# A change to a kernel

A Trainium2 kernel in raw Bass for eight cores. Each change is traced through the code before it is run; then its result is given, and at the end why.

## The inputs

From the reference program:

~~~python
kernel_name = 'mk_seq_postln_d1_jaxref_1024_0634b2'
def setup_inputs(seed: int = 0):
    np.random.seed(seed)
    _w = jnp.asarray
    def _L0_attn_setup():
        import jax, jax.numpy as jnp
        import numpy as np
        B, S, E, H, D = (2, 2048, 1024, 16, 64)
        key = jax.random.key(seed)
        ks = jax.random.split(key, 9)
        sc = 0.02
        return {'x': jax.random.normal(ks[0], (B, S, E), dtype=jnp.float32), 'Wq': jax.random.normal(ks[1], (H, E, D), dtype=jnp.float32) * sc, 'bq': jax.random.normal(ks[2], (H, D), dtype=jnp.float32) * sc, 'Wk': jax.random.normal(ks[3], (H, E, D), dtype=jnp.float32) * sc, 'bk': jax.random.normal(ks[4], (H, D), dtype=jnp.float32) * sc, 'Wv': jax.random.normal(ks[5], (H, E, D), dtype=jnp.float32) * sc, 'bv': jax.random.normal(ks[6], (H, D), dtype=jnp.float32) * sc, 'Wo': jax.random.normal(ks[7], (E, E), dtype=jnp.float32) * sc, 'bo': jax.random.normal(ks[8], (E,), dtype=jnp.float32) * sc}
    _L0_attn_in = _L0_attn_setup()
    def _L0_ffn_setup():
        import jax, jax.numpy as jnp
        import numpy as np
        DIM = 1024
        HIDDEN = 3072
        SCALE = 1.0 / 127.0
        def _dequant(w_int, dtype):
            return w_int.astype(dtype) * jnp.asarray(SCALE, dtype)
        key = jax.random.key(seed)
        k_x, k_g, k_u, k_d = jax.random.split(key, 4)
        x = jax.random.normal(k_x, (4, 2048, DIM), dtype=jnp.float32)
        w_gate = jax.random.randint(k_g, (HIDDEN, DIM), -127, 128, dtype=jnp.int32)
        w_up = jax.random.randint(k_u, (HIDDEN, DIM), -127, 128, dtype=jnp.int32)
        w_down = jax.random.randint(k_d, (DIM, HIDDEN), -127, 128, dtype=jnp.int32)
        return {'x': x, 'w_gate': w_gate, 'w_up': w_up, 'w_down': w_down}
    _L0_ffn_in = _L0_ffn_setup()
    _d = {
        "L0_attn_x": _L0_attn_in["x"],
        "L0_attn_Wq": _L0_attn_in["Wq"],
        "L0_attn_bq": _L0_attn_in["bq"],
        "L0_attn_Wk": _L0_attn_in["Wk"],
        "L0_attn_bk": _L0_attn_in["bk"],
        "L0_attn_Wv": _L0_attn_in["Wv"],
        "L0_attn_bv": _L0_attn_in["bv"],
        "L0_attn_Wo": _L0_attn_in["Wo"],
        "L0_attn_bo": _L0_attn_in["bo"],
        "L0_ffn_w_gate": _L0_ffn_in["w_gate"],
        "L0_ffn_w_up": _L0_ffn_in["w_up"],
        "L0_ffn_w_down": _L0_ffn_in["w_down"],
    }
    _x0 = _d["L0_attn_x"]
    _d["L0_attn_x"] = jax.random.normal(jax.random.fold_in(jax.random.key(seed), 1), (4, 4096, 1024), dtype=_x0.dtype)
    del _x0
    return _d
~~~

## The kernel

This version passes the check below.

~~~python
import numpy as np
import ml_dtypes
from contextlib import ExitStack
import concourse.bass as bass
import concourse.mybir as mybir
from concourse.bass_utils import run_bass_kernel_spmd
F32 = mybir.dt.float32
BF16 = mybir.dt.bfloat16
I32 = mybir.dt.int32
AF = mybir.ActivationFunctionType
ALU = mybir.AluOpType
SEQ, EMB, NHEAD, DHEAD, HID = 4096, 1024, 16, 64, 3072
NPAIR, NEC, NHC = 8, 8, 24
NQ = 2048
NTC = SEQ // 128
SCALE = 0.125
FS2 = 1.0 / (127.0 * 127.0)
EPS = 1e-5
NSLOT = 12
LAG = 3
NY2 = 4
SBUF0 = 16512
KB = 1024
class Plan:
    def __init__(self):
        self.tiles = []
        self.blocks = []
        self.block_tiles = []
        self.units = []
        self.unit_no = {}
        self.pe = []
        self.act = []
        self.dve = []
        self.batches = []
        self.batch_of = {}
        self.masked = {}
        for p in range(NPAIR):
            for t in range(4):
                c = 8 * t
                own = [[(kc, 0, 512)] for kc in range(c + 1)]
                own += [[(c + 1, 0, 448), (c + 7, 448, 64)], [(c + 2, 0, 384), (c + 6, 384, 128)],
                        [(c + 3, 0, 320), (c + 5, 320, 192)], [(c + 4, 0, 256)]]
                first = len(self.tiles)
                for i, pieces in enumerate(own):
                    if i >= c:
                        self.masked[len(self.tiles)] = len(self.masked)
                    self.tiles.append((p, t, pieces, sum(x[2] for x in pieces), i))
                self.blocks.append((p, t))
                self.block_tiles.append(range(first, len(self.tiles)))
        for b, own in enumerate(self.block_tiles):
            for i in range(0, len(own) - 1, 4):
                group = list(own[i:i + 4] if i < len(own) - 5 else own[i:])
                self.batch_of.update(dict.fromkeys(group, len(self.batches)))
                self.batches.append((b, group))
        self._first_units()
        self._attention()
        self._network()
    def _first_units(self):
        for i in range(8):
            self._unit('K', 0, i)
            self._unit('V', 0, 2 * i)
            self._unit('V', 0, 2 * i + 1)
            if i % 2:
                self._unit('Q', 0, i // 2)
            if 1 <= i <= 4:
                self._unit('V', 1, i - 1)
    def _attention(self):
        n = len(self.tiles)
        units = self._beside()
        norms = {}
        sums, parts = [], []
        nxt = 0
        def unit(g, *u):
            if u[0] != 'B':
                while parts:
                    self.dve.append(('B', parts.pop(0)))
            self._unit(*u)
            if u[0] == 'W' and u[2] == 1:
                norms.setdefault(g, []).append(u[1])
        def batch():
            b, group = self.batches[nxt]
            self.pe.append(('PV', nxt))
            if group[-1] == self.block_tiles[b][-1]:
                self.dve.append(('D', b))
                sums.append(b)
        def invert():
            b = sums.pop(0)
            self.pe.append(('U', self._new('B', b)))
            parts.extend((b, i) for i in range(3))
        for g in range(0, n, 2):
            for m in (g, g + 1):
                self.pe.append(('S', m))
                self.act.append(('X', m))
            self.act.extend(('R', qt) for qt in norms.get(g - 2, ()))
            for m in (g - 2, g - 1):
                if m in self.masked:
                    self.dve.append(('M', m))
            if parts:
                self.dve.append(('B', parts.pop(0)))
            self.dve.extend(('N', qt) for qt in norms.get(g - 4, ()))
            if nxt < len(self.batches) and self.batches[nxt][1][-1] <= g + 1 - LAG:
                batch()
                nxt += 1
                continue
            if sums:
                invert()
            for _ in range(3):
                if units and units[0][0] < g + 2:
                    unit(g, *units.pop(0)[1])
        assert not units, units
        for m in (n - 2, n - 1):
            self.dve.append(('M', m))
        self.act.extend(('R', qt) for qt in norms.get(n - 2, ()))
        for m in (n - 4, n - 2):
            self.dve.extend(('N', qt) for qt in norms.get(m, ()))
        while sums:
            invert()
        unit(n, 'W', 8, 0)
        unit(n, 'W', 8, 1)
        unit(n, 'T', 7)
        while nxt < len(self.batches):
            batch()
            nxt += 1
        invert()
        self.dve.extend(('B', x) for x in parts)
    def _beside(self):
        def kq(p):
            return [('K', p, 0), ('K', p, 1), ('Q', p, 0), ('K', p, 2), ('K', p, 3), ('Q', p, 1),
                    ('K', p, 4), ('K', p, 5), ('Q', p, 2), ('K', p, 6), ('K', p, 7), ('Q', p, 3)]
        def v(g, first, last):
            return [('V', g, i) for i in range(first, last)]
        def rows(qts):
            out = []
            for qt in qts:
                out += [('W', qt, 0), ('W', qt, 1)]
                if qt:
                    out.append(('T', qt - 1))
            return out
        beside = [(0, 66, kq(1) + v(1, 4, 10)), (66, 134, v(1, 10, 16) + kq(2)),
                  (134, 202, kq(3) + v(2, 0, 6)), (202, 270, v(2, 6, 12) + kq(4)),
                  (270, 338, v(2, 12, 16) + kq(5) + v(3, 0, 2)), (338, 406, v(3, 2, 8) + kq(6)),
                  (406, 438, v(3, 8, 16)), (438, 474, kq(7)[:9]), (474, 490, kq(7)[9:]),
                  (494, 540, rows(range(8)))]
        out = []
        for first, last, units in beside:
            out += [(first + (last - first) / len(units) * i, u) for i, u in enumerate(units)]
        return out
    def _network(self):
        def waves(*ws):
            for w in ws:
                self.pe.append(('G', w))
                self.act.append(('G', w))
                self.dve.append(('H', w))
        waves(0, 1, 2)
        self.act.append(('R', 8))
        self.dve.append(('N', 8))
        for qt in range(9, 16):
            self._unit('W', qt, 0)
            self._unit('W', qt, 1)
            self.act.append(('R', qt))
            waves(2 * qt - 15)
            self.dve.append(('N', qt))
            self._unit('T', qt - 1)
            waves(2 * qt - 14)
        waves(17)
        self._unit('T', 15)
        waves(18)
        waves(*range(19, 48))
        for half in range(2):
            if half:
                waves(*range(48, 96))
            for qt in range(8 * half, 8 * half + 8):
                self._unit('Y', qt, 0)
                if qt % 8:
                    self.dve.append(('N', 16 + qt - 1))
                self._unit('Y', qt, 1)
                self.act.append(('R', 16 + qt))
            self.dve.append(('N', 16 + qt))
    def _new(self, *unit):
        self.unit_no[unit] = len(self.units)
        self.units.append(unit)
        return self.unit_no[unit]
    def _unit(self, *unit):
        u = self._new(*unit)
        self.pe.append(('U', u))
        self.dve.append(('E', u))
    def done(self, *unit):
        return self.unit_no[unit] + 1
def build():
    nc = bass.Bass("TRN2", target_bir_lowering=False)
    es = ExitStack()
    d = {}
    for name, shape, dt in [
        ('x', (8, 128, NEC, 512), F32), ('xq', (NQ, EMB), F32),
        ('wq', (NPAIR, 128, NEC, 128), F32), ('wk', (NPAIR, 128, NEC, 128), F32),
        ('wv', (4, 128, NEC, 256), F32), ('wo', (128, NPAIR, EMB), F32),
        ('bq', (128, NPAIR), F32), ('bk', (128, NPAIR), F32),
        ('bo', (128, EMB), F32), ('bv', (128, EMB), F32),
        ('wg', (NHC, 128, NEC, 128), I32), ('wu', (NHC, 128, NEC, 128), I32),
        ('wd', (128, NHC, EMB), I32),
        ('mk', (128, 64), BF16), ('ident', (128, 128), BF16),
        ('ones_col', (128, 32), BF16), ('pick', (128, 128), BF16),
    ]:
        d[name] = nc.dram_tensor(name, list(shape), dt, kind="ExternalInput").ap()
    y = nc.dram_tensor('y', [NQ, EMB], F32, kind="ExternalOutput").ap()
    es.enter_context(nc.sbuf_tensor('arena', [128, 207 * KB], mybir.dt.uint8))
    def place(name, kb, shape, dt):
        return nc.alloc_sbuf_tensor_at(name, list(shape), dt, offset=SBUF0 + int(kb * KB))
    o_allT = place('o_allT', 0, [128, NPAIR, NQ], BF16)
    x1T = place('x1T', 0, [128, NEC, NQ], BF16)
    xT = place('xT', 32, [128, NEC, SEQ], BF16)
    x1 = place('x1', 32, [128, 16, EMB], BF16)
    y2 = place('y2', 64, [128, NY2, EMB], F32)
    wgb = place('wgb', 80, [128, 4, NEC, 128], BF16)
    wub = place('wub', 88, [128, 4, NEC, 128], BF16)
    V2 = place('V2', 96, [128, 2, NTC, 256], BF16)
    wo_sb = place('wo_sb', 96, [128, NPAIR, EMB], BF16)
    hT = place('hT', 96, [128, NHC, 1024], BF16)
    K2T = place('K2T', 128, [128, 2, SEQ], BF16)
    y1 = place('y1', 128, [128, 2, EMB], F32)
    Q2T = place('Q2T', 144, [128, 2, NQ], BF16)
    wd_sb = place('wd_sb', 144, [128, NHC, EMB], BF16)
    wq_sb = place('wq_sb', 152, [128, 2, NEC, 128], BF16)
    wk_sb = place('wk_sb', 156, [128, 2, NEC, 128], BF16)
    wv_sb = place('wv_sb', 160, [128, 2, NEC, 256], BF16)
    xq_sb = place('xq_sb', 160, [128, 2, EMB], F32)
    PT = place('PT', 168, [128, NSLOT, 2, 512], BF16)
    o_sb = place('o_sb', 192, [128, 512], F32)
    rb_sb = place('rb_sb', 194, [128, 512], F32)
    den_sb = place('den_sb', 196, [128, 512], BF16)
    zeros = place('zeros', 197, [128, 512], BF16)
    bv_sb = place('bv_sb', 198, [128, EMB], F32)
    gs = place('gs', 198, [128, 2, 512], BF16)
    bo_sb = place('bo_sb', 202, [128, EMB], F32)
    pick_sb = place('pick_sb', 206, [128, 128], BF16)
    ident = place('ident_sb', 206.25, [128, 128], BF16)
    mask_sb = place('mask_sb', 206.5, [128, 64], BF16)
    onescol = place('onescol', 206.625, [128, 32], BF16)
    bq_sb = place('bq_sb', 206.6875, [128, NPAIR], F32)
    bk_sb = place('bk_sb', 206.71875, [128, NPAIR], F32)
    eps_sb = place('eps_sb', 206.75, [128, 1], F32)
    st = place('st', 206.78125, [128, 2, 2, 6], F32)
    mv = place('mv', 206.875, [128, 2, 2], F32)
    ln_sb = place('ln_sb', 206.90625, [128, 2, 1], F32)
    rs = place('rs', 206.9375, [128, 2, 1], F32)
    ps_s = [es.enter_context(nc.psum_tensor(f'ps_s{i}', [128, 2, 512], F32)) for i in range(2)]
    ps_u = [es.enter_context(nc.psum_tensor(f'ps_u{i}', [128, 512], F32)) for i in range(2)]
    ps_o = es.enter_context(nc.psum_tensor('ps_o', [128, 512], F32))
    ps_den = es.enter_context(nc.psum_tensor('ps_den', [128, 512], F32))
    def own(ec, qt):
        return xT[:, ec, qt * 1024:(qt + 1) * 1024].rearrange("p (c k) -> p c k", k=128)[:, :, 0:64]
    def hslot(hc):
        return (hc + 8) % NHC
    plan = Plan()
    ntile = len(plan.tiles)
    def sem(name):
        return es.enter_context(nc.semaphore(name))
    sem_const = sem('sem_const')
    sem_bo = sem('sem_bo')
    sem_zero = sem('sem_zero')
    sem_xin = [sem(f'sem_xin{i}') for i in range(8)]
    sem_wk = [sem(f'sem_wk{i}') for i in range(2)]
    sem_wq = [sem(f'sem_wq{i}') for i in range(2)]
    sem_wv = [sem(f'sem_wv{i}') for i in range(2)]
    sem_wo = sem('sem_wo')
    sem_wgu = [sem(f'sem_wgu{i}') for i in range(4)]
    sem_wd = sem('sem_wd')
    sem_xq = [sem(f'sem_xq{i}') for i in range(2)]
    sem_unit = sem('sem_unit')
    sem_ev = sem('sem_ev')
    sem_s = sem('sem_s')
    sem_exp = sem('sem_exp')
    sem_mask = sem('sem_mask')
    sem_pv = sem('sem_pv')
    sem_den = sem('sem_den')
    sem_o = sem('sem_o')
    sem_rb = sem('sem_rb')
    sem_on = sem('sem_on')
    sem_xqb = sem('sem_xqb')
    sem_bn = sem('sem_bn')
    sem_mv = sem('sem_mv')
    sem_ln = sem('sem_ln')
    sem_rs = sem('sem_rs')
    sem_n = sem('sem_n')
    sem_g = sem('sem_g')
    sem_u = sem('sem_u')
    sem_silu = sem('sem_silu')
    sem_h = sem('sem_h')
    sem_y = [sem(f'sem_y{i}') for i in range(NY2)]
    consts = [('bq', bq_sb), ('bk', bk_sb), ('bv', bv_sb), ('mk', mask_sb), ('pick', pick_sb),
              ('ones_col', onescol), ('ident', ident)]
    with nc.Block() as block:
        @block.sync
        def _(sp):
            for name, dst in consts:
                sp.dma_start(dst[:], d[name]).then_inc(sem_const, 16)
            sp.wait_ge(sem_xin[7], 16)
            sp.dma_start(bo_sb[:], d['bo']).then_inc(sem_bo, 16)
            for qt in range(16):
                if qt < 2:
                    sp.wait_ge(sem_unit, plan.done('V', 3, 15))
                else:
                    sp.wait_ge(sem_ev, plan.done('W', qt - 2, 1))
                sp.dma_start(xq_sb[:, qt % 2], d['xq'][qt * 128:(qt + 1) * 128]).then_inc(
                    sem_xq[qt % 2], 16)
            for j in range(16):
                sp.wait_ge(sem_n, 16 + j + 1)
                sp.dma_start(y[j * 128:(j + 1) * 128], y2[:, j % NY2]).then_inc(sem_y[j % NY2], 16)
            for i in range(NY2):
                sp.wait_ge(sem_y[i], 16 * (16 // NY2))
        @block.gpsimd
        def _(pool):
            def load_qk(p):
                if p >= 2:
                    pool.wait_ge(sem_unit, plan.done('K', p - 2, 7))
                    pool.wait_ge(sem_unit, plan.done('Q', p - 2, 3))
                pool.dma_start(wk_sb[:, p % 2], d['wk'][p]).then_inc(sem_wk[p % 2], 16)
                pool.dma_start(wq_sb[:, p % 2], d['wq'][p]).then_inc(sem_wq[p % 2], 16)
            def load_v(g):
                if g >= 2:
                    pool.wait_ge(sem_unit, plan.done('V', g - 2, 15))
                pool.dma_start(wv_sb[:, g % 2], d['wv'][g]).then_inc(sem_wv[g % 2], 16)
            def load_x(b):
                pool.dma_start(xT[:, :, b * 512:(b + 1) * 512], d['x'][b]).then_inc(sem_xin[b], 16)
            def add_bias(qt):
                pool.wait_ge(sem_xq[qt % 2], 16 * (qt // 2 + 1))
                pool.tensor_add(xq_sb[:, qt % 2], xq_sb[:, qt % 2], bo_sb[:]).then_inc(sem_xqb, 1)
            def load_gu(i):
                if i >= 4:
                    pool.wait_ge(sem_u, 2 * (i - 3))
                hc = i % NHC
                pool.dma_start(wgb[:, i % 4], d['wg'][hc]).then_inc(sem_wgu[i % 4], 16)
                pool.dma_start(wub[:, i % 4], d['wu'][hc]).then_inc(sem_wgu[i % 4], 16)
            pool.memset(zeros[:], 0.0).then_inc(sem_zero, 1)
            pool.memset(eps_sb[:], EPS).then_inc(sem_zero, 1)
            pool.dma_start(wk_sb[:, 0], d['wk'][0]).then_inc(sem_wk[0], 16)
            load_x(0)
            load_v(0)
            load_x(1)
            load_v(1)
            pool.dma_start(wq_sb[:, 0], d['wq'][0]).then_inc(sem_wq[0], 16)
            for b in range(2, 8):
                load_x(b)
            load_qk(1)
            load_v(2)
            load_qk(2)
            load_qk(3)
            load_v(3)
            for p in range(4, NPAIR):
                load_qk(p)
            pool.wait_ge(sem_pv, plan.batch_of[plan.block_tiles[4 * 5 + 3][-1]] + 1)
            pool.dma_start(wo_sb[:], d['wo']).then_inc(sem_wo, 16)
            pool.wait_ge(sem_bo, 16)
            add_bias(0)
            add_bias(1)
            pool.wait_ge(sem_unit, plan.done('K', 7, 7))
            pool.wait_ge(sem_unit, plan.done('Q', 7, 3))
            for i in range(4):
                load_gu(i)
            for qt in range(2, 10):
                add_bias(qt)
            for qt in range(10, 16):
                load_gu(qt - 6)
                add_bias(qt)
            pool.wait_ge(sem_pv, len(plan.batches))
            pool.wait_ge(sem_n, 16)
            for c in range(6):
                pool.dma_start(wd_sb[:, 4 * c:4 * c + 4],
                               d['wd'][:, 4 * c:4 * c + 4]).then_inc(sem_wd, 16)
                load_gu(10 + c)
            for i in range(16, 2 * NHC):
                load_gu(i)
        @block.tensor
        def _(pe):
            def project(unit, ps):
                kind, a, i = unit
                if kind == 'K':
                    pe.wait_ge(sem_wk[a % 2], 16 * (a // 2 + 1))
                    if a == 0:
                        pe.wait_ge(sem_xin[i], 16)
                    for ec in range(NEC):
                        inst = pe.matmul(ps[:], wk_sb[:, a % 2, ec, :],
                                         xT[:, ec, i * 512:(i + 1) * 512],
                                         start=(ec == 0), stop=(ec == NEC - 1))
                elif kind == 'Q':
                    pe.wait_ge(sem_wq[a % 2], 16 * (a // 2 + 1))
                    for ec in range(NEC):
                        inst = pe.matmul(ps[:].rearrange("p (c k) -> p c k", k=64),
                                         wq_sb[:, a % 2, ec, :], own(ec, i),
                                         start=(ec == 0), stop=(ec == NEC - 1))
                else:
                    pe.wait_ge(sem_wv[a % 2], 16 * (a // 2 + 1))
                    for h in range(2):
                        c = 2 * i + h
                        for ec in range(NEC):
                            inst = pe.matmul(ps[:, h * 256:(h + 1) * 256],
                                             xT[:, ec, c * 128:(c + 1) * 128],
                                             wv_sb[:, a % 2, ec, :],
                                             start=(ec == 0), stop=(ec == NEC - 1))
                return inst
            def rows_out(unit, ps):
                _, qt, half = unit
                pe.wait_ge(sem_wo, 16)
                pe.wait_ge(sem_on, 4 * 7 + qt // 4 + 1)
                for hdc in range(NPAIR):
                    inst = pe.matmul(ps[:], o_allT[:, hdc, qt * 128:(qt + 1) * 128],
                                     wo_sb[:, hdc, half * 512:(half + 1) * 512],
                                     start=(hdc == 0), stop=(hdc == NPAIR - 1))
                return inst
            def transposed(qt, ps):
                pe.wait_ge(sem_n, qt + 1)
                out = ps[:].bitcast(BF16).rearrange("p (e k) -> p e k", k=128)
                for ec in range(NEC):
                    inst = pe.transpose(out[:, ec, :], x1[:, qt, ec * 128:(ec + 1) * 128], ident[:])
                return inst
            def down(unit, ps):
                _, qt, half = unit
                if qt % 8 == 0 and half == 0:
                    pe.wait_ge(sem_h, 48 * (qt // 8 + 1))
                    pe.wait_ge(sem_wd, 16 * 6)
                for hc in range(NHC):
                    inst = pe.matmul(ps[:], hT[:, hslot(hc), (qt % 8) * 128:(qt % 8 + 1) * 128],
                                     wd_sb[:, hc, half * 512:(half + 1) * 512],
                                     start=(hc == 0), stop=(hc == NHC - 1))
                return inst
            def scores(g):
                p, t, pieces, _, place = plan.tiles[g]
                if place == 0:
                    pe.wait_ge(sem_ev, plan.done('K', p, 2 * t + 1))
                    pe.wait_ge(sem_ev, plan.done('Q', p, t))
                if g >= 2:
                    pe.wait_ge(sem_exp, g - 1)
                for kc, c0, n in pieces:
                    for h in range(2):
                        r = slice(64 * h, 64 * h + 64)
                        inst = pe.matmul(ps_s[g % 2][:, h, c0:c0 + n],
                                         K2T[r, p % 2, kc * 128:(kc + 1) * 128],
                                         Q2T[r, p % 2, (t + 1) * 512 - n:(t + 1) * 512],
                                         start=True, stop=True, tile_position=(64 * h, 0))
                inst.then_inc(sem_s, 1)
            def products(n):
                b, group = plan.batches[n]
                p, t = plan.blocks[b]
                last = plan.block_tiles[b][-1]
                if plan.tiles[group[0]][4] == 0:
                    pe.wait_ge(sem_ev, plan.done('V', p // 2, 4 * t + 3))
                    if b:
                        pe.wait_ge(sem_o, b)
                        pe.wait_ge(sem_den, b)
                for g in group:
                    if g in plan.masked:
                        pe.wait_ge(sem_mask, plan.masked[g] + 1)
                    else:
                        pe.wait_ge(sem_exp, g + 1)
                    for kc, c0, n in plan.tiles[g][2]:
                        for h in range(2):
                            v0 = (p % 2) * 128 + 64 * h
                            pe.matmul(ps_o[64 * h:64 * h + 64, 512 - n:512],
                                      V2[:, (p // 2) % 2, kc, v0:v0 + 64],
                                      PT[:, g % NSLOT, h, c0:c0 + n],
                                      start=(kc == 0), stop=(g == last),
                                      tile_position=(0, 64 * h), skip_group_check=True)
                for g in group:
                    place = plan.tiles[g][4]
                    for kc, c0, n in plan.tiles[g][2]:
                        for h in range(2):
                            r = 64 * h + 32 * (place % 2)
                            inst = pe.matmul(ps_den[r:r + 32, 512 - n:512], onescol[:],
                                             PT[:, g % NSLOT, h, c0:c0 + n],
                                             start=(place < 2 and n == 512), stop=(g == last),
                                             tile_position=(0, r), skip_group_check=True)
                    if t == 0 and place == 0:
                        for h in range(2):
                            r = 64 * h + 32
                            inst = pe.matmul(ps_den[r:r + 32, :], onescol[:], zeros[:],
                                             start=True, stop=False,
                                             tile_position=(0, r), skip_group_check=True)
                inst.then_inc(sem_pv, 1)
            def wave(w):
                i, half = w // 2, w % 2
                bank, hc = ps_s[w % 2], i % NHC
                q1 = (w // 48) * 1024 + half * 512
                if w < 2:
                    pe.wait_ge(sem_exp, ntile - 1 + w)
                if half == 0:
                    pe.wait_ge(sem_wgu[i % 4], 32 * (i // 4 + 1))
                if hc == 0:
                    pe.wait_ge(sem_ev, plan.done('T', q1 // 128 + 3))
                if w >= 2:
                    pe.wait_ge(sem_silu, w - 1)
                for ec in range(NEC):
                    inst = pe.matmul(bank[:, 0, :], wgb[:, i % 4, ec, :], x1T[:, ec, q1:q1 + 512],
                                     start=(ec == 0), stop=(ec == NEC - 1))
                inst.then_inc(sem_g, 1)
                if w >= 2:
                    pe.wait_ge(sem_h, w - 1)
                for ec in range(NEC):
                    inst = pe.matmul(bank[:, 1, :], wub[:, i % 4, ec, :], x1T[:, ec, q1:q1 + 512],
                                     start=(ec == 0), stop=(ec == NEC - 1))
                inst.then_inc(sem_u, 1)
            pe.wait_ge(sem_const, 16 * len(consts))
            pe.wait_ge(sem_zero, 2)
            for what, no in plan.pe:
                if what == 'U':
                    unit, ps = plan.units[no], ps_u[no % 2]
                    if no >= 2:
                        pe.wait_ge(sem_ev, no - 1)
                    if unit[0] == 'B':
                        pe.wait_ge(sem_den, unit[1] + 1)
                        inst = pe.matmul(ps[:], pick_sb[:], den_sb[:], start=True, stop=True)
                    elif unit[0] == 'W':
                        inst = rows_out(unit, ps)
                    elif unit[0] == 'T':
                        inst = transposed(unit[1], ps)
                    elif unit[0] == 'Y':
                        inst = down(unit, ps)
                    else:
                        inst = project(unit, ps)
                    inst.then_inc(sem_unit, 1)
                elif what == 'S':
                    scores(no)
                elif what == 'PV':
                    products(no)
                else:
                    wave(no)
        @block.scalar
        def _(act):
            act.wait_ge(sem_zero, 2)
            for what, no in plan.act:
                if what == 'X':
                    cols = plan.tiles[no][3]
                    act.wait_ge(sem_s, no + 1)
                    if no >= NSLOT:
                        act.wait_ge(sem_pv, plan.batch_of[no - NSLOT] + 1)
                    act.activation(PT[:, no % NSLOT, :, 0:cols], ps_s[no % 2][:, :, 0:cols], AF.Exp,
                                   scale=SCALE).then_inc(sem_exp, 1)
                elif what == 'R':
                    act.wait_ge(sem_mv, no + 1)
                    act.activation(ln_sb[:, no % 2], mv[:, no % 2, 1:2], AF.Ln,
                                   bias=eps_sb[:]).then_inc(sem_ln, 1)
                    act.wait_ge(sem_ln, no + 1)
                    act.activation(rs[:, no % 2], ln_sb[:, no % 2], AF.Exp,
                                   scale=-0.5).then_inc(sem_rs, 1)
                else:
                    act.wait_ge(sem_g, no + 1)
                    if no >= 2:
                        act.wait_ge(sem_h, no - 1)
                    act.activation(gs[:, no % 2], ps_s[no % 2][:, 0, :], AF.Silu,
                                   scale=1.0 / 127.0).then_inc(sem_silu, 1)
        @block.vector
        def _(dve):
            def project(unit, ps):
                kind, a, i = unit
                if kind == 'K':
                    dve.tensor_scalar(K2T[:, a % 2, i * 512:(i + 1) * 512], ps[:],
                                      bk_sb[:, a:a + 1], None, ALU.add).then_inc(sem_ev, 1)
                elif kind == 'Q':
                    dve.tensor_scalar(Q2T[:, a % 2, i * 512:(i + 1) * 512], ps[:],
                                      bq_sb[:, a:a + 1], None, ALU.add).then_inc(sem_ev, 1)
                else:
                    bias = bv_sb[:, a * 256:(a + 1) * 256].unsqueeze(1)
                    dve.tensor_add(V2[:, a % 2, 2 * i:2 * i + 2, :],
                                   ps[:].rearrange("p (c f) -> p c f", c=2),
                                   bias.broadcast_to([128, 2, 256])).then_inc(sem_ev, 1)
            def normalised(b, part):
                p, t = plan.blocks[b]
                no = plan.unit_no['B', b]
                if part < 2:
                    cols = slice(part * 256, part * 256 + 256)
                    if part == 0:
                        dve.wait_ge(sem_unit, no + 1)
                        if b:
                            dve.wait_ge(sem_on, b)
                    inst = dve.reciprocal(rb_sb[:, cols], ps_u[no % 2][:, cols])
                    inst.then_inc(sem_rb if part == 0 else sem_ev, 1)
                else:
                    dve.wait_ge(sem_rb, b + 1)
                    dve.wait_ge(sem_ev, no + 1)
                    dve.wait_ge(sem_o, b + 1)
                    dve.tensor_mul(o_allT[:, p, t * 512:(t + 1) * 512], o_sb[:],
                                   rb_sb[:]).then_inc(sem_on, 1)
            def statistics(row, half, norm):
                dve.bn_stats(st[:, norm % 2, half, :], row).then_inc(sem_bn, 1)
                if half == 1:
                    dve.wait_ge(sem_bn, 2 * norm + 2)
                    dve.bn_aggr(mv[:, norm % 2, :], st[:, norm % 2]).then_inc(sem_mv, 1)
            def rows_out(unit, ps, no):
                _, qt, half = unit
                cols = slice(half * 512, (half + 1) * 512)
                if half == 0:
                    dve.wait_ge(sem_xqb, qt + 1)
                    if qt >= 2:
                        dve.wait_ge(sem_n, qt - 1)
                dve.tensor_add(y1[:, qt % 2, cols], ps[:], xq_sb[:, qt % 2, cols]).then_inc(sem_ev, 1)
                dve.wait_ge(sem_ev, no + 1)
                statistics(y1[:, qt % 2, cols], half, qt)
            def down(unit, ps, no):
                _, qt, half = unit
                cols = slice(half * 512, (half + 1) * 512)
                if half == 0 and qt >= NY2:
                    dve.wait_ge(sem_y[qt % NY2], 16 * (qt // NY2))
                dve.scalar_tensor_tensor(y2[:, qt % NY2, cols], ps[:], FS2, x1[:, qt, cols],
                                         ALU.mult, ALU.add).then_inc(sem_ev, 1)
                dve.wait_ge(sem_ev, no + 1)
                statistics(y2[:, qt % NY2, cols], half, 16 + qt)
            dve.wait_ge(sem_const, 16 * len(consts))
            for what, no in plan.dve:
                if what == 'E':
                    unit, ps = plan.units[no], ps_u[no % 2]
                    dve.wait_ge(sem_unit, no + 1)
                    if unit[0] == 'W':
                        rows_out(unit, ps, no)
                    elif unit[0] == 'T':
                        qt = unit[1]
                        dve.tensor_copy(x1T[:, :, qt * 128:(qt + 1) * 128],
                                        ps[:].bitcast(BF16).rearrange("p (e k) -> p e k", k=128)
                                        ).then_inc(sem_ev, 1)
                    elif unit[0] == 'Y':
                        down(unit, ps, no)
                    else:
                        project(unit, ps)
                elif what == 'M':
                    dve.wait_ge(sem_exp, no + 1)
                    for kc, c0, n in plan.tiles[no][2]:
                        part = PT[:, no % NSLOT, :, c0:c0 + 64]
                        inst = dve.tensor_mul(part, part,
                                              mask_sb[:].unsqueeze(1).broadcast_to([128, 2, 64]))
                    inst.then_inc(sem_mask, 1)
                elif what == 'D':
                    done = plan.batch_of[plan.block_tiles[no][-1]] + 1
                    dve.wait_ge(sem_pv, done)
                    if no:
                        dve.wait_ge(sem_unit, plan.done('B', no - 1))
                        dve.wait_ge(sem_on, no)
                    dve.tensor_copy(den_sb[:], ps_den[:]).then_inc(sem_den, 1)
                    dve.tensor_copy(o_sb[:], ps_o[:]).then_inc(sem_o, 1)
                elif what == 'B':
                    normalised(*no)
                elif what == 'N':
                    dve.wait_ge(sem_rs, no + 1)
                    if no < 16:
                        src, dst = y1[:, no % 2], x1[:, no]
                    else:
                        src = dst = y2[:, (no - 16) % NY2]
                    dve.tensor_scalar(dst, src, mv[:, no % 2, 0:1], rs[:, no % 2],
                                      ALU.subtract, ALU.mult).then_inc(sem_n, 1)
                else:
                    q0 = (no % 2) * 512
                    dve.wait_ge(sem_u, no + 1)
                    dve.wait_ge(sem_silu, no + 1)
                    if no == 48:
                        dve.wait_ge(sem_unit, plan.done('Y', 7, 1))
                    dve.tensor_mul(hT[:, hslot((no // 2) % NHC), q0:q0 + 512], ps_s[no % 2][:, 1, :],
                                   gs[:, no % 2]).then_inc(sem_h, 1)
    es.close()
    return nc
def _prep_shared(inp):
    bf = ml_dtypes.bfloat16
    Wq = np.asarray(inp['L0_attn_Wq'], np.float32)
    Wk = np.asarray(inp['L0_attn_Wk'], np.float32)
    Wv = np.asarray(inp['L0_attn_Wv'], np.float32)
    Wo = np.asarray(inp['L0_attn_Wo'], np.float32)
    bq = np.asarray(inp['L0_attn_bq'], np.float32)
    bk = np.asarray(inp['L0_attn_bk'], np.float32)
    bv = np.asarray(inp['L0_attn_bv'], np.float32)
    bo = np.asarray(inp['L0_attn_bo'], np.float32)
    wg = np.asarray(inp['L0_ffn_w_gate'], np.int32)
    wu = np.asarray(inp['L0_ffn_w_up'], np.int32)
    wd = np.asarray(inp['L0_ffn_w_down'], np.int32)
    def qk_tiles(W):
        fm = np.ascontiguousarray(np.transpose(W, (1, 0, 2)).reshape(EMB, EMB))
        out = np.empty((NPAIR, 128, NEC, 128), np.float32)
        for p in range(NPAIR):
            blk = fm[:, 128 * p:128 * (p + 1)]
            out[p] = blk.reshape(NEC, 128, 128).transpose(1, 0, 2)
        return np.ascontiguousarray(out)
    sh = {}
    sh['wq'] = qk_tiles(Wq)
    sh['wk'] = qk_tiles(Wk)
    vfm = np.transpose(Wv, (1, 0, 2)).reshape(EMB, EMB)
    v1 = vfm.reshape(NEC, 128, EMB).transpose(1, 0, 2)
    sh['wv'] = np.ascontiguousarray(
        v1.reshape(128, NEC, 4, 256).transpose(2, 0, 1, 3))
    sh['wo'] = np.ascontiguousarray(Wo.reshape(NPAIR, 128, EMB).transpose(1, 0, 2))
    sh['bq'] = np.ascontiguousarray(bq.reshape(NPAIR, 128).T)
    sh['bk'] = np.ascontiguousarray(bk.reshape(NPAIR, 128).T)
    sh['bo'] = np.ascontiguousarray(np.broadcast_to(bo.reshape(1, EMB), (128, EMB)))
    sh['bv'] = np.ascontiguousarray(np.broadcast_to(bv.reshape(1, EMB), (128, EMB)))
    sh['wg'] = np.ascontiguousarray(
        wg.reshape(NHC, 128, NEC, 128).transpose(0, 3, 2, 1))
    sh['wu'] = np.ascontiguousarray(
        wu.reshape(NHC, 128, NEC, 128).transpose(0, 3, 2, 1))
    sh['wd'] = np.ascontiguousarray(wd.T.reshape(NHC, 128, EMB).transpose(1, 0, 2))
    sh['ones_col'] = np.ones((128, 32), bf)
    pick = np.zeros((128, 128), bf)
    pick[0:64:32, 0:64] = 1
    pick[64:128:32, 64:128] = 1
    sh['pick'] = pick
    sh['ident'] = np.eye(128, dtype=bf)
    return sh
def own_rows(r):
    return np.concatenate([np.arange(128 * c + 64 * r, 128 * c + 64 * r + 64) for c in range(NTC)])
def _key_order(r):
    own = np.arange(64 * r, 64 * r + 64)
    return np.concatenate([own, (own + 64) % 128])
def _mask(r):
    keys, rows = _key_order(r), np.arange(64 * r, 64 * r + 64)
    return np.ascontiguousarray((keys[:, None] <= rows[None, :]).astype(ml_dtypes.bfloat16))
def kernel(**inputs):
    inp = {k: np.asarray(v) for k, v in inputs.items()}
    x = np.asarray(inp['L0_attn_x'], np.float32)
    sh = _prep_shared(inp)
    in_maps = []
    for c in range(8):
        s, r = c // 2, c % 2
        order = np.concatenate([128 * k + _key_order(r) for k in range(NTC)])
        m = dict(sh)
        m['x'] = np.ascontiguousarray(
            x[s][order].reshape(8, 512, NEC, 128).transpose(0, 3, 2, 1))
        m['xq'] = np.ascontiguousarray(x[s][own_rows(r)])
        m['mk'] = _mask(r)
        in_maps.append(m)
    nc = build()
    res = run_bass_kernel_spmd(nc, in_maps, core_ids=list(range(8)))
    out = np.empty((4, SEQ, EMB), np.float32)
    for c in range(8):
        out[c // 2, own_rows(c % 2)] = np.asarray(res.results[c]['y'])
    return out
~~~

## The check

Each version is built for the chip and then run in the instruction-level simulator with its race detector on. The run must end, and the outputs must be finite and agree with the reference within bounds. A version can fail by a data race, a semaphore race, a deadlock, NaN or inf, wrong values, a read of memory that it has not written, or a refusal by the build. The simulator fills memory that was never written with NaN and refuses most reads of bytes that still belong to an earlier tile. The race detector takes semaphore waits and drains, with what follows from them, as order. Queue order serves between TensorE's matmuls and transposes, except in the row-tile case below; on another engine it does not order a compute instruction's write after an earlier compute instruction's read, whatever the distance. It also counts as data races, when nothing orders them, two engines on one PSUM bank and 32-partition quadrant, reads included; two matmuls from different row tiles of one tiling mode into one bank and quadrant; and two Pool instructions in which different Q7 cores both read or both write the same 16 partitions, the cores being counted from each operand's start partition. A wait on an engine's compute instruction covers its earlier compute instructions. Most reads of SBUF or PSUM bytes last written under another tensor's name are refused, padding included.

## Change 1, to the kernel above

~~~diff
--- before.py
+++ after.py
@@ -17,6 +17,7 @@
 FS2 = 1.0 / (127.0 * 127.0)
 EPS = 1e-5
 NSLOT = 12
+DIAG = 1.5
 LAG = 3
 NY2 = 4
 SBUF0 = 16512
@@ -52,6 +53,8 @@
                 group = list(own[i:i + 4] if i < len(own) - 5 else own[i:])
                 self.batch_of.update(dict.fromkeys(group, len(self.batches)))
                 self.batches.append((b, group))
+        self.waves = [(i, half) for half in range(2) for i in range(4)]
+        self.waves += [(i, half) for i in range(4, 2 * NHC) for half in range(2)]
         self._first_units()
         self._attention()
         self._network()
@@ -68,61 +71,79 @@
         n = len(self.tiles)
         units = self._beside()
         norms = {}
-        sums, parts = [], []
+        sums = []
+        todo = []
         nxt = 0
-        def unit(g, *u):
-            if u[0] != 'B':
-                while parts:
-                    self.dve.append(('B', parts.pop(0)))
-            self._unit(*u)
-            if u[0] == 'W' and u[2] == 1:
-                norms.setdefault(g, []).append(u[1])
-        def batch():
+        def emptied(no):
+            while any(x[1] == no or x[0] == 'B' and self.unit_no['B', x[1][0]] == no for x in todo):
+                self.dve.append(todo.pop(0))
+        def fill(*u):
+            no = self._new(*u)
+            if no >= 2:
+                emptied(no - 2)
+            self.pe.append(('U', no))
+            if u[0] == 'B':
+                todo.extend(('B', (u[1], i)) for i in range(3))
+            else:
+                todo.append(('E', no))
+        def batch(g):
             b, group = self.batches[nxt]
             self.pe.append(('PV', nxt))
             if group[-1] == self.block_tiles[b][-1]:
+                if b and ('B', (b - 1, 2)) in todo:
+                    i = todo.index(('B', (b - 1, 2))) + 1
+                    self.dve.extend(todo[:i])
+                    del todo[:i]
                 self.dve.append(('D', b))
-                sums.append(b)
-        def invert():
-            b = sums.pop(0)
-            self.pe.append(('U', self._new('B', b)))
-            parts.extend((b, i) for i in range(3))
+                sums.append((g, b))
+        def later(g):
+            while todo:
+                what, x = todo.pop(0)
+                self.dve.append((what, x))
+                if what == 'B':
+                    break
+                if self.units[x][0] == 'W' and self.units[x][2] == 1:
+                    norms.setdefault(g, []).append(self.units[x][1])
         for g in range(0, n, 2):
             for m in (g, g + 1):
+                p, t, _, _, place = self.tiles[m]
+                if place == 0:
+                    emptied(self.unit_no['K', p, 2 * t + 1])
+                    emptied(self.unit_no['Q', p, t])
                 self.pe.append(('S', m))
                 self.act.append(('X', m))
             self.act.extend(('R', qt) for qt in norms.get(g - 2, ()))
             for m in (g - 2, g - 1):
                 if m in self.masked:
                     self.dve.append(('M', m))
-            if parts:
-                self.dve.append(('B', parts.pop(0)))
+            later(g)
             self.dve.extend(('N', qt) for qt in norms.get(g - 4, ()))
             if nxt < len(self.batches) and self.batches[nxt][1][-1] <= g + 1 - LAG:
-                batch()
+                batch(g)
                 nxt += 1
                 continue
-            if sums:
-                invert()
-            for _ in range(3):
+            for _ in range(2):
                 if units and units[0][0] < g + 2:
-                    unit(g, *units.pop(0)[1])
+                    fill(*units.pop(0)[1])
+            if sums and sums[0][0] <= g - 2:
+                fill('B', sums.pop(0)[1])
         assert not units, units
         for m in (n - 2, n - 1):
             self.dve.append(('M', m))
-        self.act.extend(('R', qt) for qt in norms.get(n - 2, ()))
-        for m in (n - 4, n - 2):
-            self.dve.extend(('N', qt) for qt in norms.get(m, ()))
-        while sums:
-            invert()
-        unit(n, 'W', 8, 0)
-        unit(n, 'W', 8, 1)
-        unit(n, 'T', 7)
+        assert not sums and not any(g >= n - 4 for g in norms)
+        while todo:
+            later(n)
+        for u in (('W', 4, 0), ('W', 4, 1)):
+            fill(*u)
+            later(n)
         while nxt < len(self.batches):
-            batch()
+            batch(n)
             nxt += 1
-        invert()
-        self.dve.extend(('B', x) for x in parts)
+        self._waves(0)
+        fill('B', sums[0][1])
+        self.dve.extend(todo)
+        self.act.append(('R', 4))
+        self.dve.append(('N', 4))
     def _beside(self):
         def kq(p):
             return [('K', p, 0), ('K', p, 1), ('Q', p, 0), ('K', p, 2), ('K', p, 3), ('Q', p, 1),
@@ -140,35 +161,41 @@
                   (134, 202, kq(3) + v(2, 0, 6)), (202, 270, v(2, 6, 12) + kq(4)),
                   (270, 338, v(2, 12, 16) + kq(5) + v(3, 0, 2)), (338, 406, v(3, 2, 8) + kq(6)),
                   (406, 438, v(3, 8, 16)), (438, 474, kq(7)[:9]), (474, 490, kq(7)[9:]),
-                  (494, 540, rows(range(8)))]
+                  (492, 536, rows(range(4)) + [('T', 3)])]
         out = []
         for first, last, units in beside:
-            out += [(first + (last - first) / len(units) * i, u) for i, u in enumerate(units)]
+            at = [0.0]
+            for g in range(first, last):
+                at.append(at[-1] + (DIAG if g in self.masked else 1))
+            for i, u in enumerate(units):
+                out.append((first + max(j for j, x in enumerate(at) if x <= at[-1] * i / len(units)), u))
         return out
+    def _waves(self, *ws):
+        for w in ws:
+            self.pe.append(('G', w))
+            self.act.append(('G', w))
+            self.dve.append(('H', w))
     def _network(self):
-        def waves(*ws):
-            for w in ws:
-                self.pe.append(('G', w))
-                self.act.append(('G', w))
-                self.dve.append(('H', w))
-        waves(0, 1, 2)
-        self.act.append(('R', 8))
-        self.dve.append(('N', 8))
-        for qt in range(9, 16):
+        w = 1
+        for qt in range(5, 16):
+            if qt > 5:
+                self._unit('T', qt - 2)
             self._unit('W', qt, 0)
             self._unit('W', qt, 1)
             self.act.append(('R', qt))
-            waves(2 * qt - 15)
-            self.dve.append(('N', qt))
-            self._unit('T', qt - 1)
-            waves(2 * qt - 14)
-        waves(17)
+            if qt > 5:
+                self.dve.append(('N', qt - 1))
+            if qt != 8:
+                self._waves(w)
+                w += 1
+        self.dve.append(('N', 15))
+        self._waves(w)
+        self._unit('T', 14)
         self._unit('T', 15)
-        waves(18)
-        waves(*range(19, 48))
+        self._waves(*range(w + 1, 48))
         for half in range(2):
             if half:
-                waves(*range(48, 96))
+                self._waves(*range(48, 96))
             for qt in range(8 * half, 8 * half + 8):
                 self._unit('Y', qt, 0)
                 if qt % 8:
@@ -327,7 +354,7 @@
                 pool.tensor_add(xq_sb[:, qt % 2], xq_sb[:, qt % 2], bo_sb[:]).then_inc(sem_xqb, 1)
             def load_gu(i):
                 if i >= 4:
-                    pool.wait_ge(sem_u, 2 * (i - 3))
+                    pool.wait_ge(sem_u, plan.waves.index((i - 4, 1)) + 1)
                 hc = i % NHC
                 pool.dma_start(wgb[:, i % 4], d['wg'][hc]).then_inc(sem_wgu[i % 4], 16)
                 pool.dma_start(wub[:, i % 4], d['wu'][hc]).then_inc(sem_wgu[i % 4], 16)
@@ -357,11 +384,15 @@
             pool.wait_ge(sem_unit, plan.done('Q', 7, 3))
             for i in range(4):
                 load_gu(i)
-            for qt in range(2, 10):
+            for qt in range(2, 9):
                 add_bias(qt)
-            for qt in range(10, 16):
-                load_gu(qt - 6)
+            for i in range(4, 8):
+                add_bias(i + 5)
+                load_gu(i)
+            for qt in range(13, 16):
                 add_bias(qt)
+            load_gu(8)
+            load_gu(9)
             pool.wait_ge(sem_pv, len(plan.batches))
             pool.wait_ge(sem_n, 16)
             for c in range(6):
@@ -477,9 +508,9 @@
                                              tile_position=(0, r), skip_group_check=True)
                 inst.then_inc(sem_pv, 1)
             def wave(w):
-                i, half = w // 2, w % 2
+                i, half = plan.waves[w]
                 bank, hc = ps_s[w % 2], i % NHC
-                q1 = (w // 48) * 1024 + half * 512
+                q1 = (i // NHC) * 1024 + half * 512
                 if w < 2:
                     pe.wait_ge(sem_exp, ntile - 1 + w)
                 if half == 0:
@@ -645,12 +676,13 @@
                     dve.tensor_scalar(dst, src, mv[:, no % 2, 0:1], rs[:, no % 2],
                                       ALU.subtract, ALU.mult).then_inc(sem_n, 1)
                 else:
-                    q0 = (no % 2) * 512
+                    i, half = plan.waves[no]
+                    q0 = half * 512
                     dve.wait_ge(sem_u, no + 1)
                     dve.wait_ge(sem_silu, no + 1)
                     if no == 48:
                         dve.wait_ge(sem_unit, plan.done('Y', 7, 1))
-                    dve.tensor_mul(hT[:, hslot((no // 2) % NHC), q0:q0 + 512], ps_s[no % 2][:, 1, :],
+                    dve.tensor_mul(hT[:, hslot(i % NHC), q0:q0 + 512], ps_s[no % 2][:, 1, :],
                                    gs[:, no % 2]).then_inc(sem_h, 1)
     es.close()
     return nc
~~~

### Trace

1. Hunks in diff order.
   - `DIAG = 1.5`: a pacing constant.
   - `self.waves`: maps wave number to (i, half), with the first eight waves as (0..3, 0) then (0..3, 1).
   - `_attention`: a FIFO `todo` defers DVE evictions (`ps_u`, `sem_ev`, `sem_rb`, `sem_on`). At most 2 units plus one `B` are issued per step. On PE, W4, the last PV, wave 0 and B31 close the phase.
   - `_beside`: weighted positions, rows 0..3 plus T3 over 492..536.
   - `_waves`/`_network`: W5..W15, T4..T15 and waves 1..47 in a new order.
   - Pool: `load_gu` thresholds and the `add_bias` interleave (`wgb`, `wub`, `xq_sb`, `sem_u`, `sem_xqb`).
   - `wave` and `H`: q1, q0 and `hslot` now come from `plan.waves`.

2. `sem_ev` is a counter, and `done(unit)` means unit number + 1. Does the FIFO keep DVE evictions in unit order? `fill` appends, while `emptied`, `later` and the flush in `batch` all pop from the front. `_first_units` finishes before `todo` exists, and `self.dve.extend(todo)` drains it before `_network`. A `B` gives `sem_ev` one increment, from part 1. Order and count hold. PE waits `sem_ev >= no - 1`, and `emptied(no - 2)` puts that eviction on DVE first.

3. `D` b waits for `done('B', b-1)` and `sem_on >= b`. Is that multiply already on DVE? A pair has 5+13+21+29 = 68 tiles and 1+3+5+7 = 16 batches. A batch runs at the first even g >= last + 2. Pair 6 ends at 475, so D27 is at g=478 and B27 is filled at 480. At 482 `later` takes its part 0, then `todo.index(('B', (b - 1, 2)))` flushes parts 1 and 2 ahead of D28. The same spacing repeats for each pair. Within p=0, D0 is at 6, B0 at 8, D1 at 20. This closes.

4. `emptied` and the flush drop the `norms` record that `later` makes. Can a `W(qt,1)` leave by them, so that no `R`/`N` is emitted? The last rows region needs working by hand. Its weight is 44 + 7·0.5 = 47.5, a step of 3.958. Positions are W00 492, W01 494, W10 498, W11 502, T0 506, W20 510, W21 513, T1 516, W30 520, W31 524, T2 528, T3 532. Batch steps are 496, 500, 504, and so on every 4 to 512, then 516, 520, ... 540.
   - 492 W00; 494 W01; 496 `later` records norm 0, D29.
   - 498 R0, W10, B29. 500 E W10, part 0, N0. 502 part 1, W11. 504 part 2 only, leaving E W11. 506 records norm 1, T0.
   - 508 R1; 510 N1, W20; 514 W21; 516 records norm 2, D30.
   - 518 R2, T1, B30. 520 E T1, part 0, N2. 522 part 1, W30. 524 part 2. 526 E W30, W31. 528 records norm 3.
   - 530 R3, T2; 532 N3; 534 T3; 536 E T3.

   No step fills W(qt,1) first followed by two more units, and `later` records each of norms 0 to 3 in the steps above, so nothing is lost. The asserts also hold: the last norms key is 528 < 540, and sums and units are empty.

5. The other regions. Each has at most 18 units per 34 steps, with 18 non-batch steps of two. Would `self.unit_no['K', ...]` be missing at a block start? Tile 476 needs K(7,1) and Q(7,0), from 438..474. Tile 515 needs K(7,7) and Q(7,3), whose positions 478 and 483 give steps 480 and 484. Present.
   - K(3,0) reuses K2T slot 1 at position 134. S134 and S135 precede it on PE, and the eviction waits for its unit. Ordered.
   - V(2,0) comes after twelve K/Q units, near 180, past pair 1's last PV at 138.
   - V(3,11) is near 418, ahead of block (6,2) at 426.

   No V eviction sits behind a D that needs it.

6. End of attention. DVE gets E W(4,0), E W(4,1), D31, H0, three B31 parts, N4. PE gets W4, last PV, wave 0, B31. ACT gets G0 then R4. W4 needs `sem_on >= 30`, given by B29. Wave 0 waits `sem_exp >= 543` and T3. H0 writes hT slot 8 (112 KB, V2 slot 1), and its `sem_u` wait follows the last PV on PE. `gs` lies over `bv_sb`; silu waits `sem_g`, which follows T3, past every V eviction. No cycle.

7. Network order: W5,w1; T4,W6,w2; T5,W7,w3; T6,W8; T7,W9,w4; ... T13,W15,w10; then N15, w11, T14, T15, w12.... Wave 4 is (0,1), q1=512, and needs T7: PE has issued T7, and DVE has E T7 before H4. W6 needs `sem_n >= 5`, and N4 is earlier; W7 needs 6, and N5 follows E W6. Before wave 11, N15 waits on R15, ahead of G10 on ACT. This makes progress.

8. Statistics slots use parity. E W6's `sem_n >= 5` wait follows N4, which waited on R4. So `st`, `mv` and `y1` slot 0 are free, and R6 behind `sem_mv >= 7` finds `ln_sb` and `rs` free. The remaining rows repeat this.

9. Overlays. x1T and o_allT share bytes column for column: T(qt) is evicted after both W(qt) units read column block qt. W12 onward read columns written as o_allT by B31, with `sem_on >= 32`. Waves 0..3 read only columns 0..511, written as x1T by T0..T3. hT chunks for i=0..5 are at 112..124 KB. Wave 16 (i=8) overwrites y1 at 128 KB: PE's T15 waits `sem_n >= 16` before it, and H16 waits `sem_u`. i>=16 overwrites `wo_sb`, past W15.

10. Pool. `load_gu(4..9)` wait for `sem_u` 5, 6, 7, 8, 10, 12. Could Pool and PE block each other? add_bias(9) precedes gu4, and wave 4 follows W9. add_bias(10) follows gu4, and W10 follows wave 4. The pattern continues to gu7 and W13. gu8 needs wave 9 and gu9 needs wave 11, neither needing those loads. gu10 needs 14 and feeds wave 20. No cycle. `sem_u` also covers the `wgb` reads, because up follows gate on TensorE.

11. gu weight waits occur only at half 0. (i,1) always follows (i,0), and its slot cannot be reloaded before index((i,1))+1. All 48 waves of each half of rows occur once, so `sem_h >= 48` covers every hT chunk. Wave 48 = (24,0) still waits for Y(7,1).

12. Weighing. The nearest hazard is the unrecorded norm of step 4, and it never occurs in the worked schedule. The riskiest new access is wave 4's read of x1T columns 512..1023, closed by `pe.wait_ge(sem_ev, plan.done('T', q1 // 128 + 3))` with T7 issued before it. No fault was found, so a pass is forecast.

Verdict before the run: it passes the check (chance of passing: 88 in 100).

### Result

The version passed the check. It also gave the right result on a Trainium2 chip.

## Why change 1 passed

A near version read memory that it had not written, or went out of bounds:

~~~text
RuntimeError: Attempt to read data for sbuf tensor x1T_44 (id: 8) accessed memory that's potentially conflicting with
  - o_allT_43 (line 235, 
~~~

From that version to this one:

~~~diff
--- before.py
+++ after.py
@@ -179,5 +179,5 @@
         w = 1
         for qt in range(5, 16):
-            if qt > 6:
+            if qt > 5:
                 self._unit('T', qt - 2)
             self._unit('W', qt, 0)
~~~

The easiest break is a missing transpose. `x1T` and `o_allT` share one address, so each 128-column block of `x1T` becomes valid only when its `T` unit is evicted. Attention issues T0 to T3. `_network` must issue the rest: `if qt > 5:` with `self._unit('T', qt - 2)` gives T4 at qt=6 up to T13 at qt=15, and T14 and T15 follow.

Wave 4 is `(0, 1)` and reads columns 512..1023, blocks 4 to 7. For these columns it waits only for `plan.done('T', q1 // 128 + 3)`, which is T7. `sem_ev` counts every eviction in unit order, so that wait covers T4 to T6 only if those units are in the plan.

The near version has `qt > 6`. Its first transpose there is T5, and T4 is never issued. The T7 wait is still met, and columns 512..639 still hold attention output. The message names an `x1T` read conflicting with `o_allT`; the reader is likely wave 4's gate matmul, the first to read those columns under the name `x1T`.

The rule comes from the check: most reads of bytes last written under another tensor's name are refused. The code's coverage of blocks 0 to 15 satisfies it. The simulator and chip runs both passed.

The trace in hindsight. The forecast was right. Step 7 decided it by listing T4, T5, T6 and T7 before wave 4; step 12 named that same read. Step 5's positions 478 and 483 for K(7,7) and Q(7,3) recount correctly. Eight of the sixteen tiles 474 to 489 are masked, so the weight is 20, and two thirds is 13.33. The sum is 12.5 at tile 483 and 13.5 at tile 484, so Q(7,3) sits at 483. Step 482 runs a batch, so the unit is issued at step 484. Step 4's positions and step 10's thresholds 5, 6, 7, 8, 10, 12 recount correctly. The pass settles, for the schedule run, the doubts about lost norms and a Pool against PE cycle. No step rested on left-out lines.

To carry over. When a rescheduling moves producer units between phases and consumers wait on a cumulative count for the last of them, list every producer index across all phases. Where the target is the last one's unit number + 1, as `plan.done` gives it, the wait is met even if an earlier one was never issued, and an overlaid buffer then still holds the old tensor.
